# A change to a kernel

A Trainium2 kernel in raw Bass. Each change is traced through the code before it is run; then its result is given, and at the end why.

## The kernel

This version passes the check below. Parts that the changes do not touch are left out, as marked.

~~~python
from contextlib import ExitStack, contextmanager
import concourse.bass as bass
from concourse import mybir
F32 = mybir.dt.float32
F16 = mybir.dt.float16
I32 = mybir.dt.int32
BF16 = mybir.dt.bfloat16
ALU = mybir.AluOpType
ACT = mybir.ActivationFunctionType
AX = mybir.AxisListType
P = 128
IMAGES, SIDE = 16, 16
TOKENS = IMAGES * SIDE * SIDE
# ... lines 14 to 20 stand in the diff
CHUNKS_B = [(0, 128), (128, 128), (256, FF_B - 256)]
DOWN_B = [P, P, FF_B - 2 * P + 1]
ROW_B = P + EXPERTS_B
HEADS, HDIM, WIN = 16, 8, 64
SCALE = HDIM ** -0.5
CHUNKS_C = 4
EXPERTS_D, FF_D = 8, 384
CHUNKS_D = FF_D // P
# ... lines 29 to 33 left out
ROWS_D = 8
ID_SHIFT = 2048
RANK_DIGITS, DIGIT_BITS = 3, 10
STRIDES = [4 ** k for k in reversed(range(DIGIT_BITS // 2))]
SEG = TOKENS // 4
def constants():
    import numpy as np
    p = np.arange(P)
    j, e = p // EXPERTS_B, p % EXPERTS_B
    parts = {}
    parts["ident"] = np.eye(P)
    parts["same_expert"] = e[:, None] == e[None, :]
    parts["earlier_segment"] = (e[:, None] == e[None, :]) & (j[:, None] < j[None, :])
    parts["head_of_4"] = (p[:, None] // HDIM) % 4 == np.arange(4)[None, :]
    parts["half"] = (p[:, None] // WIN) == np.arange(2)[None, :]
    u = np.arange(TILES)
    parts["token_id"] = ((u // 4 + 8 * (u % 4))[None, :] * P + p[:, None]) - ID_SHIFT
    parts["same_e16"] = p[:, None] % 16 == np.arange(16)[None, :]
    parts["same_slot_hi"] = p[:, None] // 16 == np.arange(8)[None, :]
    parts["tri"] = p[:, None] <= p[None, :]
    parts["rank8"] = np.broadcast_to(EXPERTS_D - np.arange(EXPERTS_D), (P, EXPERTS_D))
    parts["restart"] = np.broadcast_to(np.arange(EXPERTS_D * TILES) % TILES != 0, (P, EXPERTS_D * TILES))
# ... lines 56 to 72 left out
    at, cols, n = {}, [], 0
    for name, a in parts.items():
        at[name] = (n, n + a.shape[1])
# ... lines 76 to 78 left out
def window_mask():
# ... lines 80 to 86 left out
    return (-100.0 * (win[:, :, :, None] != win[:, :, None, :])).astype(np.float32).reshape(2, P, WIN)
# ... lines 88 to 105 left out
def short_pipeline(n, parts):
    for k in range(n + max(lag for _, lag in parts)):
        for fn, lag in parts:
            if 0 <= k - lag < n:
                fn(k - lag)
def metaformer(nc, const_at, x, conv_w, conv_b, w_router, router_bias, w_up, up_bias, w_down,
               qkv_w, qk_bias, v_bias, rel_bias, mask, gate_w, w1, w3, w2, const, out):
    with ExitStack() as ctx:
        def sb(name, shape, dt=F32):
            return ctx.enter_context(nc.sbuf_tensor(name, shape, dt))
        def sem(name):
            return ctx.enter_context(nc.semaphore(name))
        def dram(name, shape, dt=F32):
            return nc.dram_tensor(name, shape, dt, kind="Internal").ap()
        psum = ctx.enter_context(nc.psum_tensor("psum", [P, 8, 512], F32))
        table = dram("table", [TOKENS, ROW_B])
# ... lines 122 to 127 stand in the diff
        scratch = sb("scratch", [P, 2 * BLOCKS * PAD * PAD])
        xpad = scratch[:, :].rearrange("p (n a b) -> p n a b", n=IMAGES, a=PAD)
        cst = sb("cst", [P, const.shape[1]])
        def C(name):
            a, b = const_at[name]
            return cst[:, a:b]
        ident = C("ident")
        zeros = sb("zeros", [P, 1024])
        arena = sb("arena", [P, 3 * 2 * HEADS * WIN])
        arena_b = sb("arena_b", [P, 2 * 3 * 512])
        def shared(pool_of, offset, shape, dt=F32):
            n = 1
            for d in shape[1:]:
                n *= d
            words = n // 2 if dt in (F16, BF16) else n
            v = pool_of[:, offset:offset + words]
            if dt != F32:
                v = v.bitcast(dt)
            if len(shape) > 2:
                names = "abcdefg"[:len(shape) - 1]
# ... lines 148 to 153 stand in the diff
        spread = sb("spread", [P, TILES])
        var_eps = sb("var_eps", [P, TILES])
        std = sb("std", [P, TILES])
        rstd = sb("rstd", [P, TILES])
# ... lines 158 to 164 stand in the diff
        qkb = sb("qkb", [P, 2])
        qb_scaled = sb("qb_scaled", [P, 1])
        vb_sb = sb("vb_sb", [P, P])
        rel = sb("rel", [P, 2, HEADS * WIN])
        msk = sb("msk", [P, 2, WIN])
        k_x, at = shared(arena_b, 0, [P, 2, 4, 2 * WIN])
        q_t, at = shared(arena_b, at, [P, 2, P])
        v_x = sb("v_x", [P, 2, 2, 8, 2, HDIM + 1])
        score, at = shared(arena, 0, [P, 2, HEADS * WIN])
        prob, at = shared(arena, at, [P, 2, HEADS * WIN])
        prob_t, at = shared(arena, at, [P, 2, HEADS * WIN])
# ... lines 176 to 178 left out
        gw = sb("gw", [P, EXPERTS_D])
        w13_sb = sb("w13_sb", [P, EXPERTS_D, 2, FF_D])
        w2_sb = sb("w2_sb", [P, EXPERTS_D, CHUNKS_D, P])
# ... lines 182 to 224 left out
        rows_d, at = shared(arena, 0, [P, ROWS_D, P])
        xt_d, at = shared(arena, at, [P, 4, P])
        silu_d, at = shared(arena, at, [P, 2, FF_D])
        act_d, at = shared(arena, at, [P, 2, FF_D])
        y_d, at = shared(arena, at, [P, 4, P])
        w13_t, at = shared(arena, at, [P, 3, 2, FF_D])
# ... lines 231 to 233 left out
        wr_sb = sb("wr_sb", [P, EXPERTS_B])
        br_sb = sb("br_sb", [P, EXPERTS_B])
# ... lines 236 to 240 left out
        gate_bits, at = shared(scratch, 0, [P, RANK_DIGITS, SEG], I32)
        digit16, at = shared(scratch, at, [P, RANK_DIGITS, SEG], F16)
        key, at = shared(arena_b, 0, [P, SEG], F16)
        is_above, at = shared(arena_b, at, [P, 2, SEG], F16)
        signs16, at = shared(arena_b, at, [P, SEG], F16)
# ... lines 246 to 260 left out
        place, at = shared(arena_b, 0, [P, TILES, EXPERTS_B], I32)
        place2, at = shared(arena_b, at, [P, TILES, EXPERTS_B], I32)
        hi16, at = shared(arena_b, at, [P, TILES, EXPERTS_B], F16)
        lo16, at = shared(arena_b, at, [P, TILES, EXPERTS_B], F16)
# ... lines 265 to 274 left out
        rows_b, _ = shared(scratch, 0, [P, 4, 4, ROW_B])
        wu_sb, at = shared(arena, 0, [P, 2, FF_B])
        wd_sb, at = shared(arena, at, [P, 2, 4, 3, P])
        bu_sb = sb("bu_sb", [P, GROUPS_B, 3])
        act_b, _ = shared(arena_b, 0, [P, 2, 3, 512])
# ... lines 280 to 290 stand in the diff
        a_xn = sem("a_xn")
        a_tr = sem("a_tr")
        a_pad = sem("a_pad")
        a_conv = sem("a_conv")
# ... lines 295 to 300 stand in the diff
        b_cnt, b_sum, b_tot, b_off, b_pos, b_ptr = (sem(f"b_{s}") for s in ("cnt", "sum", "tot", "off", "pos", "ptr"))
        b_oh, b_ohmm, b_ids, b_idt, b_idx, b_int, b_key, b_digit, b_cand, b_sign, b_won, b_higher, b_nsum = (
            sem(f"b_{s}") for s in ("oh", "ohmm", "ids", "idt", "idx", "int", "key", "digit", "cand", "sign", "won",
# ... lines 304 to 309 left out
        b_init = sem("b_init")
        b_one = sem("b_one")
        b_ohhi, b_ohid = sem("b_ohhi"), sem("b_ohid")
# ... lines 313 to 321 stand in the diff
        d_tab = sem("d_tab")
        d_lane = sem("d_lane")
        d_wt, d_wi, d_ximg, d_xback = (sem(f"d_{n}") for n in ("wt", "wi", "ximg", "xback"))
        c_st = sem("c_st")
        f_scaled = sem("f_scaled")
        e_tr, e_xt, e_h1, e_h3, e_silu, e_act, e_yp, e_y, e_w, e_w2 = (
# ... lines 328 to 344 stand in the diff
                queue.dma_start(dst[:, 8 * c:8 * c + 8], src_v[:, 8 * c:8 * c + 8]).then_inc(c_ld[c], 16)
        def tile_experts(engine):
# ... lines 347 to 350 left out
        def _(sp):
            for c in range(4):
# ... lines 353 to 372 stand in the diff
            wd_v = w_down.rearrange("p (g e k c) -> p g e k c", g=GROUPS_B, e=4, k=3)
            for g in range(GROUPS_B):
                b = g % 2
                if g > 1:
# ... lines 377 to 382 stand in the diff
            normed_v = normed.rearrange("(t p) c -> p t c", p=P)
            for n in range(BLOCKS):
                sp.wait_ge(d_xn, n + 1)
                sp.dma_start(normed_v[:, 4 * n:4 * n + 4, :], extra[:, 4 * n:4 * n + 4, :]).then_inc(d_tab, 16)
            sp.wait_ge(c_res, TILES)
            x_windows = x_image.rearrange("(t line win col) k -> win line col t k", line=8, win=2, col=8)
            for w in range(2):
                for r in range(8):
                    at = WIN * w + 8 * r
                    sp.dma_start(x_windows[w, r], x_tok[at:at + 8]).then_inc(d_ximg, 16)
            sp.wait_ge(d_ximg, 16 * 16)
            sp.dma_start(x_tok[:], x_image.rearrange("(t p) c -> p t c", p=P)).then_inc(d_xback, 16)
# ... lines 395 to 404 stand in the diff
            sp.wait_ge(done, 16 * BLOCKS)
# ... lines 406 to 412 stand in the diff
            pool.wait_ge(b_init, 16 * (4 + 16))
            last_row = nc.gpsimd.to_reg(TOKENS - 1)
# ... lines 415 to 420 left out
            def add_rows(e):
# ... lines 422 to 424 left out
                nc.gpsimd.indirect_dma_start(
                    out=(y_even, y_odd)[e % 2][:, :],
# ... lines 427 to 438 left out
            for c in range(1, CHUNKS_C):
                pool.wait_ge(c_ld[c], 16 * 2)
                pool.wait_ge(c_sum, c)
# ... lines 442 to 447 stand in the diff
                nc.gpsimd.tensor_tensor(xs, xs, vb_sb[:].unsqueeze(1), ALU.add).then_inc(c_vb, 1)
            def values(t):
                pool.wait_ge(c_va, t + 1)
                if t > 1:
                    pool.wait_ge(c_av, t - 1)
                nc.gpsimd.tensor_tensor(
# ... lines 454 to 456 left out
                    C("half").unsqueeze(1).unsqueeze(3).to_broadcast([P, 16, 2, HDIM]), ALU.mult).then_inc(c_v, 1)
            def minus_peak(t):
                pool.wait_ge(c_mx, t + 1)
                v = score[:, t % 2, :].rearrange("p (h j) -> p h j", j=WIN)
                nc.gpsimd.tensor_tensor(v, v, peak[:, t % 2, :].unsqueeze(2).to_broadcast([P, HEADS, WIN]),
                                        ALU.subtract).then_inc(c_sub, 1)
            def residual(t):
                pool.wait_ge(c_o, t + 1)
                pool.wait_ge(c_vb, t + 1)
                xs = x_tok[:, t:t + 1, :]
                nc.gpsimd.tensor_tensor(xs, xs, att[:, t % 2:t % 2 + 1, :], ALU.add).then_inc(c_res, 1)
            short_pipeline(TILES, [(residual, 8), (values, 6), (minus_peak, 4), (value_bias, 1)])
            for k in range(2):
                pairs = slice(TILES * k, TILES * (k + 1))
                pool.wait_ge(d_oh, k + 1)
                nc.gpsimd.tensor_tensor(oh_value[:, pairs, 1, :], oh_tile[:, pairs, :],
                                        C("pair_no")[:, pairs].unsqueeze(2).to_broadcast([P, TILES, TILES_D]),
                                        ALU.mult).then_inc(d_oht, 1)
            pool.wait_ge(d_tab, 16 * BLOCKS)
# ... lines 476 to 503 left out
        def _(dve):
            def stats_of(tiles):
                for t in range(tiles.start, tiles.stop):
                    ins = nc.vector.bn_stats(stats[:, t, :], x_tok[:, t, :])
                ins.then_inc(dve_seq, 1)
                dve.wait_ge(dve_seq, dve_n.next())
            def variance(tiles, var_ready, eps):
                even, odd = stats[:, tiles, 1], stats[:, tiles, 4]
                nc.vector.tensor_tensor(gap[:, tiles], even, odd, ALU.subtract)
                nc.vector.tensor_tensor(mean[:, tiles], even, odd, ALU.add)
                nc.vector.tensor_tensor(spread[:, tiles], stats[:, tiles, 2], stats[:, tiles, 5],
                                        ALU.add).then_inc(dve_seq, 1)
                dve.wait_ge(dve_seq, dve_n.next())
                nc.vector.tensor_scalar(mean[:, tiles], mean[:, tiles], 0.5, None, ALU.mult)
                nc.vector.scalar_tensor_tensor(gap[:, tiles], gap[:, tiles], 0.25, gap[:, tiles], ALU.mult, ALU.mult)
                nc.vector.tensor_scalar(spread[:, tiles], spread[:, tiles], 1.0 / P, eps, ALU.mult,
                                        ALU.add).then_inc(dve_seq, 1)
                dve.wait_ge(dve_seq, dve_n.next())
                nc.vector.tensor_tensor(var_eps[:, tiles], spread[:, tiles], gap[:, tiles],
                                        ALU.add).then_inc(var_ready, 1)
            def inverse_root(tiles, sqrt_done, n):
                dve.wait_ge(sqrt_done, n)
                nc.vector.reciprocal(rstd[:, tiles], std[:, tiles]).then_inc(dve_seq, 1)
                dve.wait_ge(dve_seq, dve_n.next())
            def norm(dst, t):
                return nc.vector.tensor_scalar(dst, x_tok[:, bass.ds(t, 1), :], mean[:, bass.ds(t, 1)],
                                               rstd[:, bass.ds(t, 1)], ALU.subtract, ALU.mult)
            def block_variance(n, var_ready, eps):
# ... lines 532 to 550 stand in the diff
                xs = x_tok[:, 4 * n:4 * n + 4, :]
                nc.vector.tensor_tensor(xs, psum[:, 4 + n % 2, :].rearrange("p (t c) -> p t c", c=P), xs,
                                        ALU.add).then_inc(a_res, 1)
# ... lines 554 to 565 stand in the diff
            nc.vector.tensor_tensor(gate[:].rearrange("p (g j) e -> p g j e", j=4),
                                    logits.rearrange("p (j g) e -> p g j e", j=4),
                                    br_sb[:].unsqueeze(1).unsqueeze(1).to_broadcast([P, 8, 4, EXPERTS_B]),
# ... lines 569 to 572 left out
            nc.vector.tensor_tensor(gate[:], gate[:], top[:].unsqueeze(2).to_broadcast([P, TILES, EXPERTS_B]),
                                    ALU.subtract).then_inc(b_sub, 1)
# ... lines 575 to 577 left out
            nc.vector.reciprocal(inv[:], total[:]).then_inc(dve_seq, 1)
            dve.wait_ge(dve_seq, dve_n.next())
            nc.vector.tensor_tensor(gate[:], gate[:], inv[:].unsqueeze(2).to_broadcast([P, TILES, EXPERTS_B]),
                                    ALU.mult).then_inc(b_gate, 1)
            nc.vector.tensor_copy(same16[:], C("same_expert")).then_inc(dve_seq, 1)
            nc.vector.tensor_scalar(half_expert[:], C("same_expert"), 0.5, None, ALU.mult).then_inc(dve_seq, 1)
# ... lines 584 to 598 left out
            def rank_rounds(d):
                for k in range(len(STRIDES)):
# ... lines 601 to 613 left out
                    nc.vector.scalar_tensor_tensor(cand[:], C("won")[:, 4 * k:4 * k + 4], strides_won[:, 0:1],
                                                   moved[:], ALU.mult, ALU.add).then_inc(b_cand, 1)
# ... lines 616 to 622 left out
            with dve_n.loop(dve, RANK_DIGITS - 1, len(STRIDES) + 3) as d:
# ... lines 624 to 628 left out
                nc.vector.scalar_tensor_tensor(key[:], key[:], cand[:, 0:1], digit16[:, bass.ds(d + 1, 1)],
                                               ALU.is_equal, ALU.mult).then_inc(dve_seq, 1)
                dve_n.next()
                dve.wait_ge(b_nsum, d + 1)
                nc.vector.tensor_tensor(need[:], need[:], psum[:, 3, 4:5], ALU.subtract).then_inc(dve_seq, 1)
# ... lines 634 to 651 left out
            nc.vector.tensor_tensor_scan(n_above, zeros[:], above, 0.0, ALU.add, ALU.add).then_inc(dve_seq, 1)
            dve_n.next()
            nc.vector.tensor_tensor_scan(n_tied, zeros[:], tied, 0.0, ALU.add, ALU.add).then_inc(dve_seq, 1)
# ... lines 655 to 658 left out
            nc.vector.scalar_tensor_tensor(n_above, n_above, offs[:, 0:1], above, ALU.add, ALU.mult).then_inc(dve_seq, 1)
            dve_n.next()
            nc.vector.scalar_tensor_tensor(n_tied, n_tied, offs[:, 1:2], tied, ALU.add, ALU.mult).then_inc(dve_seq, 1)
# ... lines 662 to 688 left out
            for h in range(2):
                nc.vector.tensor_tensor(picked[:, h], psum[:, 4 + h, 0:256].rearrange("p (l e) -> p l e", e=16),
                                        C("same_e16").unsqueeze(1).to_broadcast([P, 16, 16]),
                                        ALU.mult).then_inc(dve_seq, 1)
# ... lines 693 to 696 left out
            nc.vector.tensor_tensor(ids_x[:], ids_f[:].unsqueeze(2).to_broadcast([P, 2, 8, 16]),
                                    C("same_slot_hi").unsqueeze(1).unsqueeze(3).to_broadcast([P, 2, 8, 16]),
                                    ALU.mult).then_inc(b_ids, 1)
# ... lines 700 to 716 left out
            for g in range(GROUPS_B):
# ... lines 718 to 724 left out
                for k in range(4):
                    ins = nc.vector.tensor_scalar(y_b[:, b, k, :], psum[:, 5 + b, P * k:P * (k + 1)],
                                                  rows_b[:, g % 4, k, P + 4 * g + k:P + 4 * g + k + 1], None, ALU.mult)
# ... lines 728 to 740 stand in the diff
                dve.wait_ge(c_sum, c + 1)
                stats_of(chunk(c))
                variance(chunk(c), c_var, 1e-6)
            def chunk_scale(c):
                inverse_root(chunk(c), c_sqrt, c + 1)
                nc.vector.scalar_tensor_tensor(recentre[:, chunk(c)], mean[:, chunk(c)], -1.0, rstd[:, chunk(c)],
                                               ALU.mult, ALU.mult).then_inc(c_rs, 1)
# ... lines 748 to 753 left out
            nc.vector.tensor_tensor(x_tok[:, chunk(0), :], x_tok[:, chunk(0), :], extra[:, chunk(0), :],
# ... lines 755 to 757 left out
            def keys(t):
                b = t % 2
                dve.wait_ge(c_q, t + 1)
                dve.wait_ge(c_va, t + 1)
                if t > 1:
                    dve.wait_ge(c_s, t - 1)
                nc.vector.scalar_tensor_tensor(
                    k_x[:, b], psum[:, 1, P:2 * P].unsqueeze(1).to_broadcast([P, 4, P]), qkb[:, 1:2],
                    C("head_of_4").unsqueeze(2).to_broadcast([P, 4, P]),
                    ALU.add, ALU.mult).then_inc(c_k, 1)
            def add_bias(t):
# ... lines 769 to 772 left out
                nc.vector.tensor_tensor(score[:, b, :].rearrange("p (q n) -> p q n", q=4),
                                        psum[:, 2:6, 0:4 * WIN],
                                        rel[:, b, :].rearrange("p (q n) -> p q n", q=4), ALU.add).then_inc(c_sb, 1)
# ... lines 776 to 779 left out
            def normalize(t):
                b = t % 2
                dve.wait_ge(c_av, t + 1)
                if t > 1:
                    dve.wait_ge(c_res, t - 1)
                o = psum[:, 0, P:P + HEADS * (HDIM + 1)].rearrange("p (h d) -> p h d", d=HDIM + 1)
                nc.vector.reciprocal(inv_sum[:, b, :], o[:, :, HDIM]).then_inc(c_one, 1)
                dve.wait_ge(c_one, 2 + t + 1)
                nc.vector.tensor_tensor(att[:, b, :].rearrange("p (h d) -> p h d", d=HDIM), o[:, :, 0:HDIM],
                                        inv_sum[:, b, :].unsqueeze(2).to_broadcast([P, HEADS, HDIM]),
                                        ALU.mult).then_inc(c_o, 1)
            def tile_stats(t):
                dve.wait_ge(c_res, t + 1)
                nc.vector.bn_stats(stats[:, t:t + 1, :], x_tok[:, t:t + 1, :]).then_inc(c_st, 1)
# ... lines 794 to 825 left out
            dve.wait_ge(d_log, BLOCKS)
# ... lines 827 to 836 left out
            nc.vector.tensor_tensor(ratio[:], peak2[:], peak1[:], ALU.subtract).then_inc(d_dm, 1)
# ... lines 838 to 841 left out
            nc.vector.tensor_tensor(weight2, ratio[:], weight1, ALU.mult).then_inc(d_wt, 1)
# ... lines 843 to 902 left out
            def tile_weights(t):
                nc.vector.tensor_copy(w13_t[:, t % 3], w13_sb[:, bass.ds(expert_of(t), 1), :, :]
                                      .rearrange("p e k h -> p (e k) h")).then_inc(e_w, 1)
            def down_weights(t):
                if t > 3:
                    dve.wait_ge(e_yp, t - 3)
                nc.vector.tensor_copy(w2_t[:, t % 4], w2_sb[:, bass.ds(expert_of(t), 1), :, :]
                                      .rearrange("p e k h -> p (e k) h")).then_inc(e_w2, 1)
            def product(t):
# ... lines 912 to 916 left out
                nc.vector.tensor_tensor(act_d[:, b, :], silu_d[:, b, :], psum[:, 3 + b, 0:FF_D],
                                        ALU.mult).then_inc(e_act, 1)
# ... lines 919 to 921 left out
            for t in range(RUN_D):
                product(t)
                if t + 3 < RUN_D:
                    tile_weights(t + 3)
# ... lines 926 to 932 stand in the diff
                link(ins)
                dve.wait_ge(f_scaled, n + 1)
                tiles = slice(4 * n, 4 * n + 4)
                nc.vector.tensor_tensor(x_tok[:, tiles, :], x_tok[:, tiles, :], back2[:, tiles, :],
# ... lines 937 to 943 stand in the diff
                act.wait_ge(c_var, c + 1)
                nc.scalar.activation(std[:, 8 * c:8 * c + 8], var_eps[:, 8 * c:8 * c + 8],
# ... lines 946 to 949 left out
            def block_root(n, var_ready, sqrt_done):
                act.wait_ge(var_ready, n + 1)
                nc.scalar.activation(std[:, 4 * n:4 * n + 4], var_eps[:, 4 * n:4 * n + 4],
                                     ACT.Sqrt).then_inc(sqrt_done, 1)
            def pad(n):
                if n == 0:
                    act.wait_ge(s_pad, 1)
                act.wait_ge(a_tr, n + 1)
                nc.scalar.copy(xpad[:, 2 * n:2 * n + 2, 1:SIDE + 1, 1:SIDE + 1],
                               psum[:, 0, :].rearrange("p (n a c) -> p n a c", n=2, a=SIDE)).then_inc(a_pad, 1)
            def relu(n):
                if n == 0:
                    act.wait_ge(ld_conv, 16 * len(CONV_LOADS))
                act.wait_ge(a_conv, n + 1)
                if n > 1:
                    act.wait_ge(a_back, n - 1)
                nc.scalar.activation(conv_t[:, n % 2, :], psum[:, 2 + n % 2, :], ACT.Relu,
                                     bias=conv_bs[:, 0:1]).then_inc(a_relu, 1)
            def evac_b(n):
                act.wait_ge(b_tr, n + 1)
# ... lines 970 to 977 stand in the diff
                act.wait_ge(b_int, d + 1)
                nc.scalar.activation(digit16[:, d], gate_bits[:, d], ACT.Copy, bias=1.0).then_inc(b_digit, 1)
            act.wait_ge(b_key, 1)
            with act.Fori(0, RANK_DIGITS - 1) as d:
                for k in range(len(STRIDES)):
                    act.wait_ge(b_cand, (len(STRIDES) + 1) * d + k + 1)
                    nc.scalar.activation(signs16[:], key[:], ACT.Sign, bias=cand[:, 3:4],
                                         accum_out=sign_sum[:]).then_inc(b_sign, 1)
            for k in range(len(STRIDES)):
                act.wait_ge(b_cand, (len(STRIDES) + 1) * (RANK_DIGITS - 1) + k + 1)
                nc.scalar.activation(signs16[:], key[:], ACT.Sign, bias=cand[:, 3:4],
                                     accum_out=sign_sum[:]).then_inc(b_sign, 1)
            token0 = const_at["token_id"][0]
            with act.Fori(0, TILES // 4) as i:
                for k in range(4):
# ... lines 993 to 995 left out
                    nc.scalar.activation(oh_id[:, b].rearrange("p h a e -> p (h a e)"),
                                         oh_hi[:, b].rearrange("p h a e -> p (h a e)"), ACT.Copy,
                                         scale=cst[:, bass.ds(token0 + u, 1)]).then_inc(b_ohid, 1)
            act.wait_ge(b_one, 1)
            for g in range(GROUPS_B):
                for c, (_, n) in enumerate(CHUNKS_B):
# ... lines 1002 to 1004 left out
                    nc.scalar.activation(act_b[0:n, g % 2, c, :], psum[0:n, 2 + c, :], ACT.Silu,
                                         bias=bu_sb[0:n, g, c:c + 1]).then_inc(b_act, 1)
            for k in range(2):
# ... lines 1008 to 1015 stand in the diff
                if t > 1:
                    act.wait_ge(c_tr, t - 1)
                nc.scalar.activation(xn[:, t % 2, 0, :], x_tok[:, t, :], ACT.Identity, bias=recentre[:, t:t + 1],
                                     scale=rstd[:, t:t + 1]).then_inc(c_xn, 1)
# ... lines 1020 to 1024 left out
            def evac_query_value(t):
# ... lines 1026 to 1028 left out
                nc.scalar.activation(q_t[:, t % 2, :], psum[:, 1, 0:P], ACT.Identity, bias=qb_scaled[:, 0:1],
                                     scale=SCALE).then_inc(c_q, 1)
                nc.scalar.copy(extra[:, t, :], psum[:, 1, 2 * P:3 * P]).then_inc(c_va, 1)
# ... lines 1032 to 1037 left out
            def evac_prob(t):
                b = t % 2
                if t > 1:
                    act.wait_ge(c_av, t - 1)
                for h in range(2):
                    act.wait_ge(c_pt, 2 * t + h + 1)
                    nc.scalar.copy(prob_t[:, b, 512 * h:512 * h + 512], psum[:, 6 + h, :]).then_inc(c_pe, 1)
# ... lines 1045 to 1054 left out
            def late_root():
                act.wait_ge(d_var, 2)
                nc.scalar.activation(std[:, 4 * EARLY_D:], var_eps[:, 4 * EARLY_D:], ACT.Sqrt).then_inc(d_sqrt, 1)
# ... lines 1058 to 1060 left out
            for n in range(1, BLOCKS):
# ... lines 1062 to 1066 left out
            for k in range(2):
                pairs = slice(TILES * k, TILES * (k + 1))
                act.wait_ge(d_oh, k + 1)
                nc.scalar.activation(oh_value[:, pairs, 0, :], oh_tile[:, pairs, :], ACT.Copy,
                                     scale=C("partition")).then_inc(d_ohp, 1)
# ... lines 1072 to 1087 left out
            for t in range(RUN_D):
                if t + 1 < RUN_D:
                    silu(t + 1)
                if t > 0:
                    evac_y(t - 1)
                if t + 3 < RUN_D:
# ... lines 1094 to 1100 stand in the diff
        @block.tensor
        def _(pe):
            def transpose(dst, src):
                return nc.tensor.transpose(dst, src, ident)
# ... lines 1105 to 1127 stand in the diff
                if n > 1:
                    pe.wait_ge(a_res, n - 1)
                for k in range(4):
                    ins = transpose(psum[:, 4 + n % 2, P * k:P * (k + 1)], conv_t[:, n % 2, P * k:P * (k + 1)])
                ins.then_inc(a_back, 1)
            def transpose_b(n):
                pe.wait_ge(b_xn, n + 1)
                if n > 0:
                    pe.wait_ge(b_xt, n)
                for k in range(4):
                    ins = transpose(psum[:, 1, P * k:P * (k + 1)], xn[:, 1, k, :])
                ins.then_inc(b_tr, 1)
            def route(n):
                if n == 0:
                    pe.wait_ge(ld_w, 16 * len(LOADS))
                pe.wait_ge(b_xt, n + 1)
                for k in range(4):
                    t = 4 * n + k
# ... lines 1146 to 1153 stand in the diff
                                gate[:, 4 * g:4 * g + 4, :].rearrange("p j e -> p (j e)"))
                if g % 4 == 3:
                    ins.then_inc(b_gtr, 1)
# ... lines 1157 to 1235 left out
            def products(t):
# ... lines 1237 to 1243 left out
                for w in range(2):
                    for h in range(2):
                        o = psum[WIN * h:WIN * h + WIN, 1, 2 * P + WIN * w:2 * P + WIN * (w + 1)]
                        cols = slice(2 * P + WIN * h, 2 * P + WIN * (h + 1))
                        ins = nc.tensor.matmul(o, xt[:, b, WIN * w:WIN * (w + 1)], wqkv[:, cols], start=True, stop=True)
                ins.then_inc(c_qkv, 1)
            def transpose_normed(t):
# ... lines 1251 to 1253 left out
                if t > 6:
                    pe.wait_ge(c_o, t - 6)
                transpose(psum[:, 0, 0:P], xn[:, t % 2, 0, :]).then_inc(c_tr, 1)
            def scores(t):
# ... lines 1258 to 1262 left out
                for q in range(4):
                    rows = slice(32 * q, 32 * q + 32)
# ... lines 1265 to 1269 left out
            def transpose_prob(t):
                pe.wait_ge(c_exp, t + 1)
                for h in range(2):
                    if t > 0:
                        pe.wait_ge(c_pe, 2 * t + h - 1)
                    for k in range(4):
                        at = 512 * h + P * k
                        ins = transpose(psum[:, 6 + h, P * k:P * (k + 1)], prob[:, t % 2, at:at + P])
                    ins.then_inc(c_pt, 1)
            def weigh_values(t):
                b = t % 2
                pe.wait_ge(c_pe, 2 * t + 2)
                pe.wait_ge(c_v, t + 1)
                if t > 0:
                    pe.wait_ge(c_o, t)
                pe.wait_ge(c_xt, min(t + 6, TILES - 1) + 1)
                for pair in range(8):
                    for w in range(2):
                        n = 2 * (HDIM + 1)
                        ins = nc.tensor.matmul(psum[WIN * w:WIN * (w + 1), 0, P + n * pair:P + n * (pair + 1)],
                                               prob_t[:, b, P * pair + WIN * w:P * pair + WIN * (w + 1)],
# ... lines 1291 to 1296 stand in the diff
                if n < BLOCKS:
                    pe.wait_ge(d_xn, n + 1)
                    pe.wait_ge(d_xt, n + 1)
# ... lines 1300 to 1302 left out
                if n > 0:
                    pe.wait_ge(d_xt, 2 + n)
                    for k in range(4):
                        t = 4 * (n - 1) + k
                        ins = nc.tensor.matmul(psum[:, 2, EXPERTS_D * t:EXPERTS_D * (t + 1)],
                                               xt[:, (n - 1) % 2, P * k:P * (k + 1)], gw[:], start=True, stop=True)
# ... lines 1309 to 1312 left out
            short_pipeline(TILES, [(products, 2), (transpose_normed, 1), (transpose_prob, 6), (scores, 3),
                                   (weigh_values, 7), (early_gate, 7)])
            for n in range(3, BLOCKS + 1):
# ... lines 1316 to 1374 left out
_IN_NAMES = ["x", "conv_w", "conv_b", "w_router", "b_router", "w_up", "b_up", "w_down",
             "qkv_w", "qk_bias", "v_bias", "rel_bias", "mask", "gate_w", "w1", "w3", "w2", "const"]
def lay_out(inputs):
    import numpy as np
# ... lines 1379 to 1388 stand in the diff
    down = np.zeros((EXPERTS_B, 3 * P, P), up.dtype)
    down[:, :FF_B] = a["L0_ffn_W_down"]
    down[:, FF_B] = a["L0_ffn_b_down"]
    w0 = np.stack(np.meshgrid(np.arange(8), np.arange(8), indexing="ij")).reshape(2, -1)
    rel = w0[:, :, None] - w0[:, None, :] + 7
    rel = rel[0] * 15 + rel[1]
    bias = a["L1_conv_bias_table"][rel].transpose(0, 2, 1)
    qb = a["L1_conv_qkv_b"]
    w2 = a["L1_ffn_w2"]
    v_cols = np.arange(P).reshape(HEADS // 2, 2, HDIM).transpose(1, 0, 2).ravel()
# ... lines 1399 to 1405 stand in the diff
        "w_up": up.transpose(1, 0, 2),
        "b_up": b_up.reshape(GROUPS_B, 3, P).transpose(2, 0, 1),
        "w_down": down.reshape(EXPERTS_B, 3, P, P).transpose(2, 0, 1, 3).reshape(P, -1),
        "qkv_w": a["L1_conv_qkv_w"].T[:, qkv_cols],
        "qk_bias": qb[:2 * P].reshape(2, P).T,
        "v_bias": qb[2 * P:].reshape(1, P),
        "rel_bias": np.concatenate([bias, bias]).reshape(P, HEADS * WIN),
        "mask": window_mask(),
        "gate_w": a["L1_ffn_gate_w"].T,
        "w1": a["L1_ffn_w1"].transpose(2, 0, 1),
        "w3": a["L1_ffn_w3"].transpose(2, 0, 1),
        "w2": w2.transpose(2, 0, 1).reshape(CHUNKS_D, P, EXPERTS_D, P).transpose(1, 2, 0, 3),
    }
def kernel(**inputs):
# ... lines 1420 to 1425 left out
    laid["const"], const_at = constants()
    arrays, args = {}, []
    for name in _IN_NAMES:
        a = _np.ascontiguousarray(laid[name])
        arrays[f"in_{name}_dram"] = a
        args.append(nc.dram_tensor(f"in_{name}_dram", a.shape, _mybir.dt.from_np(a.dtype), kind="ExternalInput").ap())
# ... lines 1432 to 1434 left out
    return r.results[0]["out_0_dram"].reshape(IMAGES, SIDE, SIDE, P)
~~~

## The check

Each version is built for the chip and then run in the instruction-level simulator with its race detector on. The run must end, and the outputs must be finite and agree with the reference within bounds. A version can fail by a data race, a semaphore race, a deadlock, NaN or inf, wrong values, a read of memory that it has not written, or a refusal by the build. The simulator fills memory that was never written with NaN and refuses most reads of bytes that still belong to an earlier tile. The race detector takes semaphore waits and drains, with what follows from them, as order. Queue order serves between TensorE's matmuls and transposes, except in the row-tile case below; on another engine it does not order a compute instruction's write after an earlier compute instruction's read, whatever the distance. It also counts as data races, when nothing orders them, two engines on one PSUM bank and 32-partition quadrant, reads included; two matmuls from different row tiles of one tiling mode into one bank and quadrant; and two Pool instructions in which different Q7 cores both read or both write the same 16 partitions, the cores being counted from each operand's start partition. A wait on an engine's compute instruction covers its earlier compute instructions. Most reads of SBUF or PSUM bytes last written under another tensor's name are refused, padding included.

## Change 1, to the kernel above

~~~diff
--- before.py
+++ after.py
@@ -14,7 +14,11 @@
 TILES = TOKENS // P
 BLOCKS = TILES // 4
 PAD = SIDE + 2
-TAPS = 9
+TAP_ROWS, TAP_COLS = 3, 3
+QUARTER = P // 4
+TAP_PARTS = TAP_COLS * QUARTER
+IMAGE = PAD * PAD
+SHIFTED = 2 * IMAGE - (TAP_COLS - 1)
 EXPERTS_B, GROUPS_B = 32, 8
 CAP = TOKENS // EXPERTS_B
 FF_B = 341
@@ -122,6 +126,7 @@
         y_even = dram("y_even", [TOKENS, P])
         y_odd = dram("y_odd", [TOKENS, P])
         normed = dram("normed", [TOKENS, P])
+        padded = dram("padded", [P, IMAGES * IMAGE])
         results = dram("results", [PAIRS + TILES_D * P, P])
         x_tok = sb("x_tok", [P, TILES, P])
         extra = sb("extra", [P, TILES, P])
@@ -148,6 +153,8 @@
                 v = v.rearrange(f"p ({' '.join(names)}) -> p {' '.join(names)}",
                                 **{c: d for c, d in zip(names, shape[1:])})
             return v, offset + words
+        shifted = [shared(pool_of, at, [P, 4, 2 * IMAGE])[0] for pool_of, at in
+                   ((arena, 0), (arena, 8 * IMAGE), (arena_b, 0))]
         stats = sb("stats", [P, TILES, 6])
         mean = sb("mean", [P, TILES])
         gap = sb("gap", [P, TILES])
@@ -158,7 +165,7 @@
         recentre = sb("recentre", [P, TILES])
         xn = sb("xn", [P, 2, 4, P])
         xt = sb("xt", [P, 2, 512])
-        conv_sb = sb("conv_sb", [P, TAPS, P])
+        conv_sb = sb("conv_sb", [P, TAP_ROWS, 4, QUARTER])
         conv_bs = sb("conv_bs", [P, 1])
         conv_t = sb("conv_t", [P, 2, 512])
         wqkv = sb("wqkv", [P, 3 * P])
@@ -280,11 +287,10 @@
         y_b, at = shared(arena, at, [P, 2, 4, P])
         ld_x = [sem(f"ld_x{i}") for i in range(4)]
         ld_conv = sem("ld_conv")
-        ld_ident = sem("ld_ident")
         ld_w = sem("ld_w")
+        ld_late = sem("ld_late")
         dve_seq = sem("dve_seq")
         dve_n = Tally()
-        s_zero = sem("s_zero")
         s_pad = sem("s_pad")
         a_sqrt, b_sqrt, c_sqrt, d_sqrt = (sem(f"{s}_sqrt") for s in "abcd")
         a_var, b_var, c_var, d_var = (sem(f"{s}_var") for s in "abcd")
@@ -295,6 +301,9 @@
         a_relu = sem("a_relu")
         a_back = sem("a_back")
         a_res = sem("a_res")
+        a_rs, b_rs = sem("a_rs"), sem("b_rs")
+        a_out = sem("a_out")
+        a_in = [sem(f"a_in{i}") for i in range(3)]
         b_xn, b_tr, b_xt, b_logit = (sem(f"b_{s}") for s in ("xn", "tr", "xt", "logit"))
         b_tab = sem("b_tab")
         b_sub, b_exp, b_gate, b_gtab, b_gtr = (sem(f"b_{s}") for s in ("sub", "exp", "gate", "gtab", "gtr"))
@@ -313,9 +322,9 @@
         done = sem("done")
         c_ld = [sem(f"c_ld{i}") for i in range(4)]
         (c_sum, c_rel, c_one, c_xn, c_tr, c_xt, c_qkv, c_q, c_k, c_v, c_s, c_sb, c_mx, c_sub, c_exp, c_pt,
-         c_pe, c_av, c_o, c_res, c_va, c_vb, c_qb, c_rs) = (sem(f"c_{s}") for s in (
+         c_pe, c_av, c_o, c_res, c_va, c_vb, c_rs) = (sem(f"c_{s}") for s in (
              "sum", "rel", "one", "xn", "tr", "xt", "qkv", "q", "k", "v", "s", "sb", "mx", "sub", "exp",
-             "pt", "pe", "av", "o", "res", "va", "vb", "qb", "rs"))
+             "pt", "pe", "av", "o", "res", "va", "vb", "rs"))
         (d_xn, d_tr, d_xt, d_log, d_dm, d_ex, d_sel, d_pre, d_map, d_oh, d_ohp, d_oht, d_inv, d_idx) = (
             sem(f"d_{s}") for s in ("xn", "tr", "xt", "log", "dm", "ex", "sel", "pre", "map", "oh", "ohp", "oht",
                                     "inv", "idx"))
@@ -328,17 +337,18 @@
             sem(f"e_{s}") for s in ("tr", "xt", "h1", "h3", "silu", "act", "yp", "y", "w", "w2"))
         e_ld = [sem(f"e_ld{i}") for i in range(ROWS_D)]
         e_st = [sem(f"e_st{i}") for i in range(4)]
-        f_back = [sem(f"f_back{i}") for i in range(BLOCKS)]
+        f_back = [sem(f"f_back{i}") for i in range(4)]
         f_sum = sem("f_sum")
         x_v = x.rearrange("(t p) c -> p t c", p=P)
         out_v = out.rearrange("(t p) c -> p t c", p=P)
         block = ctx.enter_context(nc.Block())
-        CONV_LOADS = [(conv_sb[:], conv_w.rearrange("p (t c) -> p t c", t=TAPS)), (conv_bs[:], conv_b)]
-        LOADS = [(cst[:, P:], const[:, P:]), (wr_sb[:], w_router), (br_sb[:], router_bias.partition_broadcast(P)),
-                 (bu_sb[:], up_bias),
-                 (wqkv[:], qkv_w), (qkb[:], qk_bias), (vb_sb[:], v_bias.partition_broadcast(P)), (rel[:, 0, :], rel_bias),
-                 (rel[:, 1, :], rel_bias), (msk[:], mask.rearrange("h p j -> p h j")), (gw[:], gate_w),
-                 (w13_sb[:, :, 0, :], w1), (w13_sb[:, :, 1, :], w3), (w2_sb[:], w2)]
+        CONV_LOADS = [(ident, const[:, 0:P]), (conv_sb[0:TAP_PARTS], conv_w.rearrange("p (t q c) -> p t q c", t=TAP_ROWS, q=4)),
+                      (conv_bs[:], conv_b)]
+        LOADS = [(wr_sb[:], w_router), (br_sb[:], router_bias.partition_broadcast(P)), (bu_sb[:], up_bias),
+                 (cst[:, P:], const[:, P:])]
+        LATE_LOADS = [(wqkv[:], qkv_w), (qkb[:], qk_bias), (vb_sb[:], v_bias.partition_broadcast(P)),
+                      (rel[:, 0, :], rel_bias), (rel[:, 1, :], rel_bias), (msk[:], mask.rearrange("h p j -> p h j")),
+                      (gw[:], gate_w), (w13_sb[:, :, 0, :], w1), (w13_sb[:, :, 1, :], w3), (w2_sb[:], w2)]
         def reload(queue, src, dst):
             src_v = src.rearrange("(t p) c -> p t c", p=P)
             for c in range(4):
@@ -353,20 +363,33 @@
                 sp.dma_start(x_tok[:, 8 * c:8 * c + 8, :], x_v[:, 8 * c:8 * c + 8, :]).then_inc(ld_x[c], 16)
             for dst, src in LOADS:
                 sp.dma_start(dst, src).then_inc(ld_w, 16)
-            sp.wait_ge(s_zero, 1)
-            for c in range(4):
-                sp.dma_start(y_odd.rearrange("(p line) c -> p (line c)", p=P)[:, 1024 * c:1024 * (c + 1)],
-                             zeros[:]).then_inc(b_init, 16)
+            def spread_block(n):
+                cols = slice(2 * IMAGE * n, 2 * IMAGE * (n + 1))
+                sp.wait_ge(a_pad, n + 1)
+                sp.dma_start(padded[:, cols], scratch[:, cols]).then_inc(a_out, 16)
+                sp.wait_ge(a_out, 16 * (n + 1))
+                if n > 2:
+                    sp.wait_ge(a_conv, n - 2)
+                by_quarter = padded.rearrange("(q p) f -> p q f", q=4)
+                for dx in range(TAP_COLS):
+                    at = 2 * IMAGE * n + dx
+                    sp.dma_start(shifted[n % 3][QUARTER * dx:QUARTER * (dx + 1), :, 0:SHIFTED],
+                                 by_quarter[:, :, at:at + SHIFTED]).then_inc(a_in[n % 3], 16)
             tab_v = table.rearrange("(t p) c -> p t c", p=P)
-            for n in range(BLOCKS):
+            def table_block(n):
                 sp.wait_ge(b_xn, n + 1)
                 sp.dma_start(tab_v[:, 4 * n:4 * n + 4, 0:P], xn[:, 1]).then_inc(b_tab, 16)
+            short_pipeline(BLOCKS, [(spread_block, 0), (table_block, 6)])
             sp.wait_ge(a_res, BLOCKS)
             y_windows = y_even.rearrange("(t win line col) k -> line win col t k", win=2, line=8, col=8)
             for r in range(8):
                 for w in range(2):
                     at = 16 * r + 8 * w
                     sp.dma_start(y_windows[r, w], x_tok[at:at + 8]).then_inc(b_init, 16)
+            sp.wait_ge(s_pad, 2)
+            for c in range(4):
+                sp.dma_start(y_odd.rearrange("(p line) c -> p (line c)", p=P)[:, 1024 * c:1024 * (c + 1)],
+                             zeros[:]).then_inc(b_init, 16)
             sp.wait_ge(b_gate, 1)
             for j in range(4):
                 sp.dma_start(tab_v[:, 8 * j:8 * j + 8, P:ROW_B], gate[:, j:TILES:4, :]).then_inc(b_gtab, 16)
@@ -377,6 +400,8 @@
                     sp.wait_ge(b_down, g - 1)
                 sp.dma_start(wu_sb[:, b, :], w_up[:, g:g + 1, :]).then_inc(b_w[b], 16)
                 sp.dma_start(wd_sb[:, b], wd_v[:, g:g + 1]).then_inc(b_w[b], 16)
+            for dst, src in LATE_LOADS:
+                sp.dma_start(dst, src).then_inc(ld_late, 16)
             for k in range(2):
                 sp.wait_ge(b_sc[k], 16 * 16)
             reload(sp, y_even, x_tok)
@@ -395,10 +420,10 @@
             results_v = results[0:PAIRS, :].rearrange("(k t p) c -> k p t c", k=2, p=P)
             for b in range(4):
                 sp.wait_ge(e_st[b], 16 * len(range(b, RUN_D, 4)))
-            for n in range(BLOCKS):
+            for c in range(4):
                 for k, dst in enumerate((back1, back2)):
-                    sp.dma_start(dst[:, 4 * n:4 * n + 4, :],
-                                 results_v[k, :, 4 * n:4 * n + 4, :]).then_inc(f_back[n], 16)
+                    sp.dma_start(dst[:, 8 * c:8 * c + 8, :],
+                                 results_v[k, :, 8 * c:8 * c + 8, :]).then_inc(f_back[c], 16)
             for n in range(BLOCKS):
                 sp.wait_ge(f_sum, n + 1)
                 sp.dma_start(out_v[:, 4 * n:4 * n + 4, :], x_tok[:, 4 * n:4 * n + 4, :]).then_inc(done, 16)
@@ -406,7 +431,15 @@
         @block.gpsimd
         def _(pool):
             nc.gpsimd.memset(scratch[:], 0.0).then_inc(s_pad, 1)
-            nc.gpsimd.memset(zeros[:], 0.0).then_inc(s_zero, 1)
+            nc.gpsimd.memset(zeros[:], 0.0).then_inc(s_pad, 1)
+            for n in range(BLOCKS):
+                pool.wait_ge(a_rs, n + 1)
+                if n > 0:
+                    pool.wait_ge(a_tr, n)
+                for t in range(4 * n, 4 * n + 4):
+                    ins = nc.gpsimd.tensor_scalar(xn[:, 0, t % 4, :], x_tok[:, t, :], mean[:, t:t + 1], rstd[:, t:t + 1],
+                                                  ALU.subtract, ALU.mult)
+                ins.then_inc(a_xn, 1)
             pool.wait_ge(b_tab, 16 * BLOCKS)
             pool.wait_ge(b_gtab, 64)
             pool.wait_ge(b_idx, 1)
@@ -442,6 +475,7 @@
                 tiles = slice(8 * c, 8 * c + 8)
                 nc.gpsimd.tensor_tensor(x_tok[:, tiles, :], x_tok[:, tiles, :], extra[:, tiles, :],
                                         ALU.add).then_inc(c_sum, 1)
+            pool.wait_ge(ld_late, 16 * len(LATE_LOADS))
             def value_bias(t):
                 pool.wait_ge(c_xn, t + 1)
                 xs = x_tok[:, t:t + 1, :]
@@ -532,19 +566,14 @@
                 tiles = slice(4 * n, 4 * n + 4)
                 stats_of(tiles)
                 variance(tiles, var_ready, eps)
-            def block_norm(n, slot, sqrt_done, ready):
-                inverse_root(slice(4 * n, 4 * n + 4), sqrt_done, n + 1)
-                for k in range(4):
-                    ins = norm(xn[:, slot, k, :], 4 * n + k)
-                ins.then_inc(ready, 1)
             def variance_a(n):
                 if n % 2 == 0:
                     dve.wait_ge(ld_x[n // 2], 16)
                 block_variance(n, a_var, 1e-6)
-            def norm_a(n):
-                if n > 0:
-                    dve.wait_ge(a_tr, n)
-                block_norm(n, 0, a_sqrt, a_xn)
+            def scale_a(n):
+                dve.wait_ge(a_sqrt, n + 1)
+                tiles = slice(4 * n, 4 * n + 4)
+                nc.vector.reciprocal(rstd[:, tiles], std[:, tiles]).then_inc(a_rs, 1)
             def residual(n):
                 dve.wait_ge(a_back, n + 1)
                 dve.wait_ge(a_xn, n + 1)
@@ -554,12 +583,12 @@
             def variance_b(n):
                 dve.wait_ge(a_res, n + 1)
                 block_variance(n, b_var, 1e-5)
-            def norm_b(n):
-                if n > 0:
-                    dve.wait_ge(b_tr, n)
-                    dve.wait_ge(b_tab, 16 * n)
-                block_norm(n, 1, b_sqrt, b_xn)
-            short_pipeline(BLOCKS, [(variance_a, 0), (norm_a, 0), (norm_b, 4), (residual, 3), (variance_b, 3)])
+            def scale_b(n):
+                tiles = slice(4 * n, 4 * n + 4)
+                inverse_root(tiles, b_sqrt, n + 1)
+                nc.vector.scalar_tensor_tensor(recentre[:, tiles], mean[:, tiles], -1.0, rstd[:, tiles], ALU.mult,
+                                               ALU.mult).then_inc(b_rs, 1)
+            short_pipeline(BLOCKS, [(variance_a, 0), (residual, 4), (variance_b, 4), (scale_a, 0), (scale_b, 4)])
             dve.wait_ge(b_logit, BLOCKS)
             dve.wait_ge(ld_w, 16 * len(LOADS))
             logits = psum[:, 6:8, :].rearrange("p a (t e) -> p (a t) e", e=EXPERTS_B)
@@ -728,13 +757,15 @@
                 ins.then_inc(b_y, 1)
             def heads(ap):
                 return ap.rearrange("p (h j) -> p h j", j=WIN)
+            dve.wait_ge(ld_late, 16 * len(LATE_LOADS))
             for w in range(2):
                 nc.vector.tensor_tensor(heads(rel[:, w, :]), heads(rel[:, w, :]),
                                         msk[:, w, :].unsqueeze(1).to_broadcast([P, HEADS, WIN]),
                                         ALU.add).then_inc(c_rel, 1)
                 nc.vector.tensor_copy(v_x[:, w, :, :, :, HDIM].rearrange("p w a h -> p (w a) h"),
                                       C("half").unsqueeze(1).to_broadcast([P, 16, 2])).then_inc(c_one, 1)
-            dve.wait_ge(c_rel, 2)
+            nc.vector.tensor_scalar(qb_scaled[:], qkb[:, 0:1], SCALE, None, ALU.mult).then_inc(c_rel, 1)
+            dve.wait_ge(c_rel, 3)
             def chunk(c):
                 return slice(8 * c, 8 * c + 8)
             def chunk_variance(c):
@@ -926,7 +957,7 @@
                     down_weights(t + 3)
             dve.wait_ge(d_xback, 16)
             for n in range(BLOCKS):
-                dve.wait_ge(f_back[n], 16 * 2)
+                dve.wait_ge(f_back[n // 2], 16 * 2)
                 for t in range(4 * n, 4 * n + 4):
                     ins = nc.vector.scalar_tensor_tensor(x_tok[:, t, :], back1[:, t, :], weights_i[:, 0, t:t + 1],
                                                          x_tok[:, t, :], ALU.mult, ALU.add)
@@ -937,7 +968,6 @@
                                         ALU.add).then_inc(f_sum, 1)
         @block.scalar
         def _(act):
-            act.dma_start(ident, const[:, 0:P]).then_inc(ld_ident, 16)
             for dst, src in CONV_LOADS:
                 act.dma_start(dst, src).then_inc(ld_conv, 16)
             def chunk_root(c):
@@ -970,8 +1000,17 @@
                 if n > 1:
                     act.wait_ge(b_logit, n - 1)
                 nc.scalar.copy(xt[:, n % 2, :], psum[:, 1, :]).then_inc(b_xt, 1)
-            short_pipeline(BLOCKS, [(lambda n: block_root(n, a_var, a_sqrt), 0), (pad, 0), (relu, 2),
-                                    (lambda n: block_root(n, b_var, b_sqrt), 4), (evac_b, 5)])
+            def norm_b(n):
+                act.wait_ge(b_rs, n + 1)
+                if n > 0:
+                    act.wait_ge(b_tr, n)
+                    act.wait_ge(b_tab, 16 * n)
+                for t in range(4 * n, 4 * n + 4):
+                    ins = nc.scalar.activation(xn[:, 1, t % 4, :], x_tok[:, t, :], ACT.Identity, bias=recentre[:, t:t + 1],
+                                               scale=rstd[:, t:t + 1])
+                ins.then_inc(b_xn, 1)
+            short_pipeline(BLOCKS, [(pad, 1), (norm_b, 5), (lambda n: block_root(n, a_var, a_sqrt), 0),
+                                    (evac_b, 6), (relu, 3), (lambda n: block_root(n, b_var, b_sqrt), 4)])
             act.wait_ge(b_sub, 1)
             nc.scalar.activation(gate[:], gate[:], ACT.Exp).then_inc(b_exp, 1)
             for d in range(RANK_DIGITS):
@@ -1008,8 +1047,7 @@
                 act.wait_ge(b_sc[k], 16 * 16)
             reload(act, y_odd, extra)
             chunk_root(0)
-            nc.scalar.mul(qb_scaled[:], qkb[:, 0:1], SCALE).then_inc(c_qb, 1)
-            act.wait_ge(c_qb, 1)
+            act.wait_ge(c_rel, 3)
             def norm_tile(t):
                 if t % 8 == 0:
                     act.wait_ge(c_rs, t // 8 + 1)
@@ -1094,7 +1132,7 @@
                     rows_t(t + 3)
             evac_y(RUN_D - 1)
             for n in range(BLOCKS):
-                act.wait_ge(f_back[n], 16 * 2)
+                act.wait_ge(f_back[n // 2], 16 * 2)
                 for t in range(4 * n, 4 * n + 4):
                     ins = nc.scalar.activation(back2[:, t, :], back2[:, t, :], ACT.Copy, scale=weights_i[:, 1, t:t + 1])
                 ins.then_inc(f_scaled, 1)
@@ -1105,23 +1143,22 @@
             def transpose_a(n):
                 pe.wait_ge(a_xn, n + 1)
                 if n == 0:
-                    pe.wait_ge(ld_ident, 16)
+                    pe.wait_ge(ld_conv, 16 * len(CONV_LOADS))
                 if n > 0:
                     pe.wait_ge(a_pad, n)
                 for k in range(4):
                     ins = transpose(psum[:, 0, P * k:P * (k + 1)], xn[:, 0, k, :])
                 ins.then_inc(a_tr, 1)
             def convolve(n):
-                if n == 0:
-                    pe.wait_ge(ld_conv, 16 * len(CONV_LOADS))
-                pe.wait_ge(a_pad, n + 1)
+                pe.wait_ge(a_in[n % 3], 16 * TAP_COLS * (n // 3 + 1))
                 if n > 1:
                     pe.wait_ge(a_relu, n - 1)
-                for tap in range(TAPS):
-                    dy, dx = tap // 3, tap % 3
-                    ins = nc.tensor.matmul(psum[:, 2 + n % 2, :], conv_sb[:, tap, :],
-                                           xpad[:, 2 * n:2 * n + 2, dy:dy + SIDE, dx:dx + SIDE],
-                                           start=tap == 0, stop=tap == TAPS - 1)
+                for dy in range(TAP_ROWS):
+                    for q in range(4):
+                        pixels = shifted[n % 3][0:TAP_PARTS, q, :].rearrange("p (i a b) -> p i a b", i=2, a=PAD)
+                        ins = nc.tensor.matmul(psum[QUARTER * q:QUARTER * (q + 1), 2 + n % 2, :],
+                                               conv_sb[0:TAP_PARTS, dy, q, :], pixels[:, :, dy:dy + SIDE, 0:SIDE],
+                                               start=dy == 0, stop=dy == TAP_ROWS - 1)
                 ins.then_inc(a_conv, 1)
             def transpose_back(n):
                 pe.wait_ge(a_relu, n + 1)
@@ -1146,8 +1183,7 @@
                     ins = nc.tensor.matmul(psum[:, 6 + t // 16, EXPERTS_B * (t % 16):EXPERTS_B * (t % 16 + 1)],
                                            xt[:, n % 2, P * k:P * (k + 1)], wr_sb[:], start=True, stop=True)
                 ins.then_inc(b_logit, 1)
-            short_pipeline(BLOCKS, [(transpose_a, 0), (transpose_b, 5), (convolve, 1), (transpose_back, 2),
-                                    (route, 6)])
+            short_pipeline(BLOCKS, [(convolve, 3), (transpose_b, 6), (transpose_back, 4), (transpose_a, 0), (route, 7)])
             pe.wait_ge(b_gate, 1)
             for g in range(8):
                 ins = transpose(psum[:, g // 4, P * (g % 4):P * (g % 4 + 1)],
@@ -1291,6 +1327,7 @@
                                                v_x[:, b, w, pair].rearrange("p h d -> p (h d)"), start=True, stop=True)
                 ins.then_inc(c_av, 1)
             pe.wait_ge(c_one, 2)
+            pe.wait_ge(ld_late, 16 * len(LATE_LOADS))
             def gate_block(n):
                 if n == 0:
                     pe.wait_ge(c_sb, TILES)
@@ -1379,10 +1416,11 @@
     a = {k: np.asarray(v) for k, v in inputs.items()}
     k = a["L0_conv_kernel"]
     width = k.shape[2]
-    conv = np.zeros((P, TAPS, P), k.dtype)
-    for g in range(P // width):
-        s = slice(g * width, (g + 1) * width)
-        conv[s, :, s] = k.reshape(TAPS, width, P)[:, :, s].transpose(1, 0, 2)
+    conv = np.zeros((TAP_COLS, QUARTER, TAP_ROWS, 4, QUARTER), k.dtype)
+    for co in range(P):
+        q, o = divmod(co, QUARTER)
+        i = o // width * width
+        conv[:, i:i + width, :, q, o] = k[:, :, :, co].transpose(1, 2, 0)
     up = a["L0_ffn_W_up"]
     b_up = np.zeros((GROUPS_B, 3 * P), up.dtype)
     b_up[:, :FF_B] = a["L0_ffn_b_up"]
@@ -1399,7 +1437,7 @@
     qkv_cols = np.concatenate([np.arange(2 * P), 2 * P + v_cols])
     return {
         "x": a["x"].reshape(TOKENS, P),
-        "conv_w": conv.reshape(P, TAPS * P),
+        "conv_w": conv.reshape(TAP_PARTS, TAP_ROWS * P),
         "conv_b": a["L0_conv_bias"].reshape(P, 1),
         "w_router": a["L0_ffn_W_router"],
         "b_router": a["L0_ffn_b_router"],
~~~

### Trace

1. Diff, in order.
   - Constants: `TAPS` becomes `TAP_ROWS, TAP_COLS`, plus `QUARTER`=32, `TAP_PARTS`=96, `IMAGE`=324, `SHIFTED`=646.
   - DRAM `padded` [128, 5184]; three `shifted` views over `arena` and `arena_b`; `conv_sb` reshaped.
   - Semaphores: `ld_ident`, `s_zero`, `c_qb` go; `ld_late`, `a_rs`, `b_rs`, `a_out`, `a_in[3]` come; `f_back` shrinks to 4.
   - Loads: `ident` joins `CONV_LOADS`; `LATE_LOADS` is split from `LOADS`.
   - SP: `spread_block`, `table_block` in a pipeline; the y_odd zero stores move; late loads; `f_back` by chunk.
   - Pool: zero memset raises `s_pad`; block norms into `xn` slot 0; wait on `ld_late`.
   - DVE: `norm_a`, `norm_b` replaced by `scale_a`, `scale_b`; `qb_scaled` made here.
   - ACT: `norm_b` added; pipeline lags changed; waits on `c_rel` and `f_back`.
   - PE: `convolve` rewritten on column tiles; lags changed; wait on `ld_late`.
   - Host: conv weights repacked.

2. Space and views. One `shifted` view is 4*648 = 2592 words. `arena` holds 3*2*16*64 = 6144 words, and the two views end at 2592+2592 = 5184. `arena_b` holds 3072, and the third view ends at 2592. All fit.

3. Does the convolution read past what the DMAs write? The DMA fills columns 0 to 645 on partitions 0-31, 32-63, 64-95. The matmul view is `[:, :, dy:dy + SIDE, 0:SIDE]`; its largest index, at i=1, dy=2, row 15, column 15, is 324 + 17*18 + 15 = 645. It reads exactly to the last written word. On the source side n=7, dx=2 ends at 7*648+2+646 = 5184, the end of `padded`.

4. Weights: partition 32*dx+i with quarter q carries channel 32q+i shifted by dx. The host writes `conv[:, i:i + width, :, q, o]` with `k[:, :, :, co].transpose(1, 2, 0)`, which is [dx, in, dy]. The layout agrees, given groups that lie within 32 channels. The value of `width` is not printed.

5. Is the PSUM use legal? Four matmuls per dy write quadrants q=0..3 of bank 2+n%2, all with operands from partition 0, hence one row tile and different column tiles. By the Trainium skill's PSUM page, a starting matmul clears bits per bank and written quadrant, so `start=dy == 0` for one q does not disturb the others. Reuse of the bank waits on `a_relu` n-1. Clean.

6. `a_in` and `a_out`: each `a_in[n % 3]` gains 48 per trip. Block 7 waits on `a_in[1]` for 48*3 = 144. The refill of slot n%3 waits for `a_conv` n-2, and that convolution had itself waited for the earlier 48, so no two trips mix. `a_out` is waited in full before the next increment.

7. Is `zeros` ordered before DVE's scans now that `s_zero` is gone? Pool issues the memset before its norms; DVE's `residual` waits `a_xn`, an increment of a later Pool instruction, and a wait covers earlier ones. Ordered. `s_pad` reaches 1 and 2 from one queue, so ACT's wait for 1 covers the scratch memset.

8. Pool norms: `a_rs` follows the reciprocal, slot 0 of `xn` is freed by `a_tr` n, and `variance_b` overwrites `mean` only after `residual` waits `a_xn` n+1. No open access.

9. The new pipelines have to be run against each other. `short_pipeline` at step k calls each function in list order with k-lag. SP: `[(spread_block, 0), (table_block, 6)]`. ACT: `pad` 1, `norm_b` 5, root a 0, `evac_b` 6, `relu` 3, root b 4.
   - ACT step 0: root a(0). Step 1: pad(0), root a(1). Step 3: pad(2), root a(3), relu(0).
   - ACT step 4: pad(3), root a(4), relu(1), root b(0). Root b(0) needs `b_var` 1 from DVE step 4, which needs `a_back` 1 from PE step 4, which needs `a_relu` 1 from ACT step 3. It proceeds.
   - ACT step 5: pad(4), norm_b(0), root a(5), relu(2), root b(1). norm_b(0) has only `b_rs` 1, from DVE `scale_b(0)` in step 4. It raises `b_xn` to 1.
   - ACT step 6: pad(5) makes `a_pad` 6, then norm_b(1).

10. What does norm_b(1) wait for? `act.wait_ge(b_tab, 16 * n)` with n=1 needs `b_tab` at 16. The only printed increment is in `table_block`: `sp.dma_start(tab_v[:, 4 * n:4 * n + 4, 0:P], xn[:, 1]).then_inc(b_tab, 16)`. So `table_block(0)` must have run.

11. When does SP reach `table_block(0)`? k-6 = 0 gives step 6, and within step 6 `spread_block(6)` stands first in the list. `spread_block(6)` opens with `sp.wait_ge(a_pad, n + 1)`, so it needs `a_pad` at 7. That seventh increment is `pad(6)`, which with lag 1 is ACT step 7.

12. Could another route free it? ACT issues in program order, so step 7 stays behind the blocked norm_b(1) of step 6. SP likewise stays at the `a_pad` wait and never issues table DMA 0, although `b_xn` is already 1. Pool, DVE and PE raise neither `b_tab` nor `a_pad` in any printed line. DVE stops as well: `scale_a(6)` needs `a_sqrt` 7, from root a(6), which follows norm_b(1) in ACT step 6. The cycle is SP `a_pad` 7, then ACT pad(6), behind norm_b(1), then `b_tab` 16, then SP `table_block(0)`, behind `spread_block(6)`. No timing alters it.

13. Was this cycle closed earlier by something removed? Before, SP issued all table blocks in a plain loop that waited only for `b_xn`, with no wait on `a_pad`, so SP never stood behind the padding. The new coupling is what makes the loop.

14. The rest, briefly. `c_rel` rises 2+1 and is waited at 3. `b_init` still totals 4+16 DMAs. Consumers of late loads wait: Pool before `vb_sb`, DVE before `rel`, PE before the QKV products. Arena reuse by `wu_sb` follows SP's `a_res` wait. `f_back[n // 2]` at 32 matches two DMAs per chunk.

15. Weighing: memory accesses traced up to the sixth block are ordered, and the operands are legal. The circular wait of steps 10 to 12 is certain on every schedule and occurs well before any output is stored. The forecast is a run that stops with SP on `a_pad` and ACT on `b_tab`.

Verdict before the run: it deadlocks (chance of passing: 3 in 100).

### Result

The version deadlocked.

~~~text
DeadlockException: Deadlock detected!
simulate(): machine quiescent with 23 timeline(s) still parked — deadlock:
  core 0 I-100: parked on SemWait { wait: SyncWait { sync_type: semaphore, id: 119, ant_name: Some("a_pad"), wait_mode: sem_ge_imm, wait_value: Some(7), wait_reg: None }, receive_overhead_ns: 0 }
  core 0 I-1236: parked on SemWait { wait: SyncWait { sync_type: semaphore, id: 109, ant_name: Some("a_sqrt"), wait_mode: sem_ge_imm, wait_value: Some(7), wait_reg: None }, receive_overhead_ns: 7 }
  core 0 I-298: parked on SemWait { wait: SyncWait { sync_type: semaphore, id: 124, ant_name: Some("a_rs"), wait_mode: sem_ge_imm, wait_value: Some(7), wait_reg: None }, receive_overhead_ns: 8 }
  core 0 I-4375: parked on SemWait { wait: SyncWait { sync_type: semaphore, id: 134, ant_name: Some("b_tab"), wait_mode: sem_ge_imm, wait_value: Some(16), wait_reg: None }, receive_overhead_ns: 8 }
[cut]
~~~

## Trying a fix

Steps 10 to 12 name this cycle: `a_pad` 7 is SP's wait in `spread_block(6)`, `b_tab` 16 ACT's in `norm_b(1)`; `a_sqrt` 7 and `a_rs` 7 follow. The message is cut thereafter. The lag in `(table_block, 6)` must let `table_block(0)` precede `spread_block(6)`.

~~~diff
--- before.py
+++ after.py
@@ -380,5 +380,5 @@
                 sp.wait_ge(b_xn, n + 1)
                 sp.dma_start(tab_v[:, 4 * n:4 * n + 4, 0:P], xn[:, 1]).then_inc(b_tab, 16)
-            short_pipeline(BLOCKS, [(spread_block, 0), (table_block, 6)])
+            short_pipeline(BLOCKS, [(spread_block, 0), (table_block, 5)])
             sp.wait_ge(a_res, BLOCKS)
             y_windows = y_even.rearrange("(t win line col) k -> line win col t k", win=2, line=8, col=8)
~~~

With lag 5, `table_block(m - 1)` follows `spread_block(m + 4)`, which needs `a_pad` m+5; `pad(m + 4)` supplies that just before `norm_b(m)`. Its `a_conv` wait is m+2, from PE step m+4, also before. No cycle appears in the other pipelines retraced this way, and no count or space changes. The remaining risk is a race, refused read or wrong convolution value that the early stop hid, notably in the left-out lines; passing is likelier. Chance of passing: 77 in 100.

The patched version passed the check.

The run confirms that lag 5 ends the circular wait and that nothing behind it fails the check; the patched version was not run on a chip. It cures the fault. The cause's "The lag in `(table_block, 6)` must let" is too narrow: listing `table_block` first at lag 6 gives SP the same sequence as the patch, and by the code lag 6 for ACT's `norm_b` also breaks the cycle, since `pad(6)` then precedes `norm_b(1)` (not run). Given up is only the placing of `spread_block(6)` ahead of `table_block(0)` and of `spread_block(7)` ahead of `table_block(1)`.

## Why change 1 failed

The rule comes from the code: each engine issues its own program in order, so a wait also holds back every later entry of that engine's pipeline, whatever those entries need. The Trainium skill's page on hangs names unsatisfiable semaphore waits as a cause, so a chip would hang too (not run).

Before the change the wait on `b_tab` stood in DVE's `norm_b`, ACT's pipeline held none, and SP's table loop waited only for `b_xn`.

The trace in hindsight. Steps 9 to 12 decided it and hold; step 12 also foresaw `scale_a(6)` stopped. Recounted: largest index 645, `a_in[1]` 144 for block 7, `c_rel` 3. Step 4 rested on a `width` value that is not printed. The patched version differs from the failing one only in the SP pipeline line, so its pass bears out, for the checker, the weight layout of step 4.

To carry over. When two engines' software pipelines wait on each other, run both by step with their lags and list order, and check that no wait needs an increment that the other engine issues only after waiting, directly or through other engines, for an entry that stands later in the first engine's program, in the same step or a later one.
